# Filler matmuls on the tensor engine, before the recurrence and inside its steps, with a zero operand and its semaphore count

A Trainium2 kernel in raw Bass, reviewed for correctness before it was run.

## The reference

~~~python
import numpy as np
import jax
import jax.numpy as jnp
def _softmax(x, axis=-1):
    return jax.nn.softmax(x, axis=axis)
def _gelu(x):
    return jax.nn.gelu(x, approximate=True)
def _silu(x):
    return jax.nn.silu(x)
def _sigmoid(x):
    return jax.nn.sigmoid(x)
def _layernorm(x, axis=-1, eps=1e-05):
    m = jnp.mean(x, axis=axis, keepdims=True)
    v = jnp.var(x, axis=axis, keepdims=True)
    return (x - m) / jnp.sqrt(v + eps)
def _scatter_add(tgt, idx, src, axis=0):
    return tgt.at[idx].add(src)
def _segment_sum(src, seg, n):
    return jax.ops.segment_sum(src, seg, n)
kernel_name = 'mk_conv_seq_d1_conv_nhwc256_r2_4ada1e'
def setup_inputs(seed: int=0):
    np.random.seed(seed)
    _w = jnp.asarray
    def _rec_inputs():
        import jax
        import jax.numpy as jnp
        _gk = jax.random.key(seed)
        x = -0.0003929 + 0.9999 * jax.random.normal(jax.random.fold_in(_gk, 1), (16, 32, 32, 128), jnp.float32)
        return x
    x = _rec_inputs()
    def _L0_conv_setup():
        import jax, jax.numpy as jnp
        import numpy as np
        B, H, W, DIM = (16, 32, 32, 128)
        EXPAND = 2
        D_INNER = DIM * EXPAND
        HID = D_INNER // 2
        def _resize_linear_axis(x, out_size, axis):
            in_size = x.shape[axis]
            scale = in_size / out_size
            src = (jnp.arange(out_size, dtype=jnp.float32) + 0.5) * scale - 0.5
            src = jnp.clip(src, 0.0, in_size - 1)
            i0 = jnp.floor(src).astype(jnp.int32)
            i1 = jnp.minimum(i0 + 1, in_size - 1)
            w = src - i0.astype(jnp.float32)
            x0 = jnp.take(x, i0, axis=axis)
            x1 = jnp.take(x, i1, axis=axis)
            shape = [1] * x.ndim
            shape[axis] = out_size
            w = w.reshape(shape)
            return x0 * (1.0 - w) + x1 * w
        def _avgpool3_mean(g):
            s = jax.lax.reduce_window(g, 0.0, jax.lax.add, (1, 1, 3, 3), (1, 1, 1, 1), [(0, 0), (0, 0), (1, 1), (1, 1)])
            return (s / 9.0).mean(axis=(2, 3))
        def _gru_dir(xp, whh, bhh, reverse):
            hid = whh.shape[1]
            h0 = jnp.zeros((xp.shape[0], hid), xp.dtype)
            def step(h, xt):
                gh = h @ whh.T + bhh
                xr, xz, xn = jnp.split(xt, 3, axis=-1)
                hr, hz, hn = jnp.split(gh, 3, axis=-1)
                r = jax.nn.sigmoid(xr + hr)
                z = jax.nn.sigmoid(xz + hz)
                n = jnp.tanh(xn + r * hn)
                h_new = (1.0 - z) * n + z * h
                return (h_new, h_new)
            _, ys = jax.lax.scan(step, h0, jnp.swapaxes(xp, 0, 1), reverse=reverse)
            return jnp.swapaxes(ys, 0, 1)
        def _forward(x, ln_gamma, ln_beta, mlp_w1, mlp_b1, mlp_w2, mlp_b2, in_w, in_b, gru_wih_f, gru_whh_f, gru_bih_f, gru_bhh_f, gru_wih_b, gru_whh_b, gru_bih_b, gru_bhh_b, out_w, out_b):
            Bx, Hx, Wx, C = x.shape
            mu = x.mean(-1, keepdims=True)
            var = ((x - mu) ** 2).mean(-1, keepdims=True)
            xn = (x - mu) / jnp.sqrt(var + 1e-05) * ln_gamma + ln_beta
            gray = xn.mean(-1)[:, None]
            gp = jnp.pad(gray, ((0, 0), (0, 0), (1, 1), (1, 1)), mode='reflect')
            grad_h = jnp.abs(gp[:, :, :, 2:] - gp[:, :, :, :-2])
            grad_v = jnp.abs(gp[:, :, 2:, :] - gp[:, :, :-2, :])
            grad_h = _resize_linear_axis(grad_h, Hx, axis=2)
            grad_v = _resize_linear_axis(grad_v, Wx, axis=3)
            grad_d = (grad_h + grad_v) * 0.5
            grad_a = jnp.abs(grad_h - grad_v)
            scores = jnp.concatenate([_avgpool3_mean(g) for g in (grad_h, grad_v, grad_d, grad_a)], axis=1)
            h1 = jax.nn.relu(scores @ mlp_w1.T + mlp_b1)
            logits = h1 @ mlp_w2.T + mlp_b2
            probs = jax.nn.softmax(logits, axis=-1)
            idx = jnp.argmax(probs, axis=-1)
            seq_h = xn.reshape(Bx, Hx * Wx, C)
            seq_v = jnp.swapaxes(xn, 1, 2).reshape(Bx, Hx * Wx, C)
            seq = jnp.where((idx == 1)[:, None, None], seq_v, seq_h)
            z = seq @ in_w.T + in_b
            yf = _gru_dir(z @ gru_wih_f.T + gru_bih_f, gru_whh_f, gru_bhh_f, False)
            yb = _gru_dir(z @ gru_wih_b.T + gru_bih_b, gru_whh_b, gru_bhh_b, True)
            y = jnp.concatenate([yf, yb], axis=-1) @ out_w.T + out_b
            return x + y.reshape(Bx, Hx, Wx, C)
        ks = jax.random.split(jax.random.key(seed), 10)
        g = lambda i, shape, s=0.05: jax.random.normal(ks[i], shape, dtype=jnp.float32) * s
        return {'x': jax.random.normal(ks[0], (B, H, W, DIM), dtype=jnp.float32), 'ln_gamma': jnp.ones((DIM,), jnp.float32), 'ln_beta': jnp.zeros((DIM,), jnp.float32), 'mlp_w1': g(1, (32, 4), 0.3), 'mlp_b1': jnp.zeros((32,), jnp.float32), 'mlp_w2': g(2, (4, 32), 0.3), 'mlp_b2': jnp.zeros((4,), jnp.float32), 'in_w': g(3, (D_INNER, DIM)), 'in_b': jnp.zeros((D_INNER,), jnp.float32), 'gru_wih_f': g(4, (3 * HID, D_INNER)), 'gru_whh_f': g(5, (3 * HID, HID)), 'gru_bih_f': jnp.zeros((3 * HID,), jnp.float32), 'gru_bhh_f': jnp.zeros((3 * HID,), jnp.float32), 'gru_wih_b': g(6, (3 * HID, D_INNER)), 'gru_whh_b': g(7, (3 * HID, HID)), 'gru_bih_b': jnp.zeros((3 * HID,), jnp.float32), 'gru_bhh_b': jnp.zeros((3 * HID,), jnp.float32), 'out_w': g(8, (DIM, D_INNER)), 'out_b': jnp.zeros((DIM,), jnp.float32)}
    _L0_conv_all = _L0_conv_setup()
    _L0_conv_in = {k: v for k, v in _L0_conv_all.items() if k in ('ln_gamma', 'ln_beta', 'mlp_w1', 'mlp_b1', 'mlp_w2', 'mlp_b2', 'in_w', 'in_b', 'gru_wih_f', 'gru_whh_f', 'gru_bih_f', 'gru_bhh_f', 'gru_wih_b', 'gru_whh_b', 'gru_bih_b', 'gru_bhh_b', 'out_w', 'out_b')}
    del _L0_conv_all
    return {'x': x, 'L0_conv_ln_gamma': _L0_conv_in['ln_gamma'], 'L0_conv_ln_beta': _L0_conv_in['ln_beta'], 'L0_conv_mlp_w1': _L0_conv_in['mlp_w1'], 'L0_conv_mlp_b1': _L0_conv_in['mlp_b1'], 'L0_conv_mlp_w2': _L0_conv_in['mlp_w2'], 'L0_conv_mlp_b2': _L0_conv_in['mlp_b2'], 'L0_conv_in_w': _L0_conv_in['in_w'], 'L0_conv_in_b': _L0_conv_in['in_b'], 'L0_conv_gru_wih_f': _L0_conv_in['gru_wih_f'], 'L0_conv_gru_whh_f': _L0_conv_in['gru_whh_f'], 'L0_conv_gru_bih_f': _L0_conv_in['gru_bih_f'], 'L0_conv_gru_bhh_f': _L0_conv_in['gru_bhh_f'], 'L0_conv_gru_wih_b': _L0_conv_in['gru_wih_b'], 'L0_conv_gru_whh_b': _L0_conv_in['gru_whh_b'], 'L0_conv_gru_bih_b': _L0_conv_in['gru_bih_b'], 'L0_conv_gru_bhh_b': _L0_conv_in['gru_bhh_b'], 'L0_conv_out_w': _L0_conv_in['out_w'], 'L0_conv_out_b': _L0_conv_in['out_b']}
def reference(x, L0_conv_ln_gamma, L0_conv_ln_beta, L0_conv_mlp_w1, L0_conv_mlp_b1, L0_conv_mlp_w2, L0_conv_mlp_b2, L0_conv_in_w, L0_conv_in_b, L0_conv_gru_wih_f, L0_conv_gru_whh_f, L0_conv_gru_bih_f, L0_conv_gru_bhh_f, L0_conv_gru_wih_b, L0_conv_gru_whh_b, L0_conv_gru_bih_b, L0_conv_gru_bhh_b, L0_conv_out_w, L0_conv_out_b):
    import jax
    import jax.numpy as jnp
    def _L0_conv_ref(x, ln_gamma, ln_beta, mlp_w1, mlp_b1, mlp_w2, mlp_b2, in_w, in_b, gru_wih_f, gru_whh_f, gru_bih_f, gru_bhh_f, gru_wih_b, gru_whh_b, gru_bih_b, gru_bhh_b, out_w, out_b):
        import jax, jax.numpy as jnp
        import numpy as np
        B, H, W, DIM = (16, 32, 32, 128)
        EXPAND = 2
        D_INNER = DIM * EXPAND
        HID = D_INNER // 2
        def _resize_linear_axis(x, out_size, axis):
            in_size = x.shape[axis]
            scale = in_size / out_size
            src = (jnp.arange(out_size, dtype=jnp.float32) + 0.5) * scale - 0.5
            src = jnp.clip(src, 0.0, in_size - 1)
            i0 = jnp.floor(src).astype(jnp.int32)
            i1 = jnp.minimum(i0 + 1, in_size - 1)
            w = src - i0.astype(jnp.float32)
            x0 = jnp.take(x, i0, axis=axis)
            x1 = jnp.take(x, i1, axis=axis)
            shape = [1] * x.ndim
            shape[axis] = out_size
            w = w.reshape(shape)
            return x0 * (1.0 - w) + x1 * w
        def _avgpool3_mean(g):
            s = jax.lax.reduce_window(g, 0.0, jax.lax.add, (1, 1, 3, 3), (1, 1, 1, 1), [(0, 0), (0, 0), (1, 1), (1, 1)])
            return (s / 9.0).mean(axis=(2, 3))
        def _gru_dir(xp, whh, bhh, reverse):
            hid = whh.shape[1]
            h0 = jnp.zeros((xp.shape[0], hid), xp.dtype)
            def step(h, xt):
                gh = h @ whh.T + bhh
                xr, xz, xn = jnp.split(xt, 3, axis=-1)
                hr, hz, hn = jnp.split(gh, 3, axis=-1)
                r = jax.nn.sigmoid(xr + hr)
                z = jax.nn.sigmoid(xz + hz)
                n = jnp.tanh(xn + r * hn)
                h_new = (1.0 - z) * n + z * h
                return (h_new, h_new)
            _, ys = jax.lax.scan(step, h0, jnp.swapaxes(xp, 0, 1), reverse=reverse)
            return jnp.swapaxes(ys, 0, 1)
        def _forward(x, ln_gamma, ln_beta, mlp_w1, mlp_b1, mlp_w2, mlp_b2, in_w, in_b, gru_wih_f, gru_whh_f, gru_bih_f, gru_bhh_f, gru_wih_b, gru_whh_b, gru_bih_b, gru_bhh_b, out_w, out_b):
            Bx, Hx, Wx, C = x.shape
            mu = x.mean(-1, keepdims=True)
            var = ((x - mu) ** 2).mean(-1, keepdims=True)
            xn = (x - mu) / jnp.sqrt(var + 1e-05) * ln_gamma + ln_beta
            gray = xn.mean(-1)[:, None]
            gp = jnp.pad(gray, ((0, 0), (0, 0), (1, 1), (1, 1)), mode='reflect')
            grad_h = jnp.abs(gp[:, :, :, 2:] - gp[:, :, :, :-2])
            grad_v = jnp.abs(gp[:, :, 2:, :] - gp[:, :, :-2, :])
            grad_h = _resize_linear_axis(grad_h, Hx, axis=2)
            grad_v = _resize_linear_axis(grad_v, Wx, axis=3)
            grad_d = (grad_h + grad_v) * 0.5
            grad_a = jnp.abs(grad_h - grad_v)
            scores = jnp.concatenate([_avgpool3_mean(g) for g in (grad_h, grad_v, grad_d, grad_a)], axis=1)
            h1 = jax.nn.relu(scores @ mlp_w1.T + mlp_b1)
            logits = h1 @ mlp_w2.T + mlp_b2
            probs = jax.nn.softmax(logits, axis=-1)
            idx = jnp.argmax(probs, axis=-1)
            seq_h = xn.reshape(Bx, Hx * Wx, C)
            seq_v = jnp.swapaxes(xn, 1, 2).reshape(Bx, Hx * Wx, C)
            seq = jnp.where((idx == 1)[:, None, None], seq_v, seq_h)
            z = seq @ in_w.T + in_b
            yf = _gru_dir(z @ gru_wih_f.T + gru_bih_f, gru_whh_f, gru_bhh_f, False)
            yb = _gru_dir(z @ gru_wih_b.T + gru_bih_b, gru_whh_b, gru_bhh_b, True)
            y = jnp.concatenate([yf, yb], axis=-1) @ out_w.T + out_b
            return x + y.reshape(Bx, Hx, Wx, C)
        return _forward(x, ln_gamma, ln_beta, mlp_w1, mlp_b1, mlp_w2, mlp_b2, in_w, in_b, gru_wih_f, gru_whh_f, gru_bih_f, gru_bhh_f, gru_wih_b, gru_whh_b, gru_bih_b, gru_bhh_b, out_w, out_b)
    def _gn(v, G=32, eps=1e-05):
        B_, H_, W_, C_ = v.shape
        g = v.reshape(B_, H_, W_, G, C_ // G)
        m = jnp.mean(g, axis=(1, 2, 4), keepdims=True)
        s = jnp.var(g, axis=(1, 2, 4), keepdims=True)
        return ((g - m) / jnp.sqrt(s + eps)).reshape(v.shape)
    def _ln_c(v, eps=1e-06):
        m = jnp.mean(v, axis=-1, keepdims=True)
        s = jnp.var(v, axis=-1, keepdims=True)
        return (v - m) / jnp.sqrt(s + eps)
    def _ln_t(v, eps=1e-05):
        m = jnp.mean(v, axis=-1, keepdims=True)
        s = jnp.var(v, axis=-1, keepdims=True)
        return (v - m) / jnp.sqrt(s + eps)
    def _to_tokens(v):
        B_, H_, W_, C_ = v.shape
        return v.reshape(B_, H_ * W_, C_)
    def _from_tokens(t, like):
        return t.reshape(like.shape)
    x = _L0_conv_ref(x, L0_conv_ln_gamma, L0_conv_ln_beta, L0_conv_mlp_w1, L0_conv_mlp_b1, L0_conv_mlp_w2, L0_conv_mlp_b2, L0_conv_in_w, L0_conv_in_b, L0_conv_gru_wih_f, L0_conv_gru_whh_f, L0_conv_gru_bih_f, L0_conv_gru_bhh_f, L0_conv_gru_wih_b, L0_conv_gru_whh_b, L0_conv_gru_bih_b, L0_conv_gru_bhh_b, L0_conv_out_w, L0_conv_out_b)
    return x
_drawn_inputs = setup_inputs
def setup_inputs(seed=0):
    import zlib
    import numpy as np
    out = dict(_drawn_inputs(seed))
    spreads = {'L0_conv_ln_gamma': (1.0, 0.2),
     'L0_conv_ln_beta': (0.0, 0.271),
     'L0_conv_mlp_b1': (0.0, 0.1),
     'L0_conv_mlp_b2': (0.0, 0.1),
     'L0_conv_in_b': (0.0, 0.1),
     'L0_conv_gru_bih_f': (0.0, 0.1),
     'L0_conv_gru_bhh_f': (0.0, 0.287),
     'L0_conv_gru_bih_b': (0.0, 0.1),
     'L0_conv_gru_bhh_b': (0.0, 0.282),
     'L0_conv_out_b': (0.0, 0.1)}
    factors = {}
    for name, (base, spread) in spreads.items():
        noise = np.random.default_rng([zlib.crc32(name.encode()), seed]).standard_normal(out[name].shape)
        drawn = base * np.exp(spread * noise) if base else spread * noise
        out[name] = jnp.asarray(drawn.astype(out[name].dtype))
    for name, factor in factors.items():
        out[name] = (out[name] * factor).astype(out[name].dtype)
    return out
~~~

## The kernel before

This version passed the check below.

Parts that the change does not touch are left out, as marked.

~~~python
from contextlib import ExitStack
import concourse.bass as bass
from concourse import mybir
P = 128
B, H, WD, C = 16, 32, 32, 128
L = H * WD
DI = 2 * C
HID = 128
TB = 8
NBLK = L // TB
RING = 2 * TB
COLS = 2 * B
TPP = L // P
EDGE = 2 * TB
EARLY = 16
SLOTS = 4
JA = 1
N_PE = 14
BIG = 1.5 * 2.0 ** 12
NORM_MIN = 2.0 ** 5
TOP = 2.0 ** 14
EPS = 1e-5
F32 = mybir.dt.float32
BF16 = mybir.dt.bfloat16
F16 = mybir.dt.float16
I32 = mybir.dt.int32
ALU = mybir.AluOpType
ACT = mybir.ActivationFunctionType
AX = mybir.AxisListType.X
G_R, G_Z, G_N, G_HN = range(4)
C_IDENT = 0
C_LEFT = C_IDENT + P
C_LEFT_EDGE = C_LEFT + P
C_RIGHT = C_LEFT_EDGE + P
C_RIGHT_EDGE = C_RIGHT + P
C_DIFF = C_RIGHT_EDGE + P
C_RESIZE = C_DIFF + P
C_WEIGHTS = C_RESIZE + P
C_POOL = C_WEIGHTS + 3 * TPP
C_IND = C_POOL + 3 * TPP * 4
C_END = C_IND + 2 * P
def shape_constants():
    import numpy as np
    t = np.zeros((P, C_END), np.float32)
    t[:, C_IDENT:C_IDENT + P] = np.eye(P)
    resize = np.zeros((H, H))
    taps = np.zeros((WD, 3))
    edge = np.full(H, 3.0)
    edge[[0, H - 1]] = 2.0
    for i in range(H):
        src = min(max((i + 0.5) * (H + 2) / H - 0.5, 0.0), H + 1)
        lo = int(np.floor(src))
        w = src - lo
        for k, v in ((lo, 1.0 - w), (min(lo + 1, H + 1), w)):
            row = k - 1
            taps[i, row - i + 1] += v
            row = -row if row < 0 else (2 * (H - 1) - row if row > H - 1 else row)
            resize[row, i] += v
    pool_h = resize @ edge
    share = 1.0 / (9.0 * H * WD)
    per_row = P // H
    weights = t[:, C_WEIGHTS:C_WEIGHTS + 3 * TPP].reshape(P, 3, TPP)
    pool = np.zeros((P, 3, TPP, 4))
    for p in range(P):
        h, k = divmod(p, per_row)
        if k > 0:
            t[p - 1, C_LEFT + p] = 1.0
        else:
            t[p, C_LEFT_EDGE + p] = 1.0
        if k < per_row - 1:
            t[p + 1, C_RIGHT + p] = 1.0
        else:
            t[p, C_RIGHT_EDGE + p] = 1.0
        if 0 < h < H - 1:
            t[p + per_row, C_DIFF + p] = 1.0 / C
            t[p - per_row, C_DIFF + p] = -1.0 / C
        for h2 in range(H):
            t[p, C_RESIZE + h2 * per_row + k] = resize[h, h2] / C
        for j in range(TPP):
            w = k * TPP + j
            weights[p, :, j] = taps[w]
            pool[p, 0, j, 0] = pool_h[h] * edge[w] * share / C
            pool[p, 1, j, 1] = edge[h] * pool_h[w] * share
            pool[p, 0:2, j, 2] = 0.5 * pool[p, 0:2, j, 0:2].sum(-1)
            pool[p, 2, j, 3] = edge[h] * edge[w] * share
    t[:, C_WEIGHTS:C_WEIGHTS + 3 * TPP] = weights.reshape(P, 3 * TPP)
    t[:, C_POOL:C_POOL + 3 * TPP * 4] = pool.reshape(P, 3 * TPP * 4)
    ind = t[:, C_IND:C_IND + 2 * P].reshape(P, TB, 2, B)
    for part in range(3):
        for d in range(2):
            ind[3 * d + part, :, d, :] = 1.0
    t[:, C_IND:C_IND + 2 * P] = ind.reshape(P, 2 * P)
    return t
def build(nc, x, gamma, beta, w1t, b1, w2t, b2, in_w, in_b, wiht, whht, bih, bhh, outwt, out_b, consts, out):
    ctx = ExitStack()
    def sb(name, shape, dt=F32):
        return ctx.enter_context(nc.sbuf_tensor(name, shape, dt))
    def sem(name):
        return ctx.enter_context(nc.semaphore(name))
    seq = sb("seq", [P, B, L])
    big = sb("big", [P, L * B])
    seq_v = big[:, :].rearrange("c (b t) -> c b t", b=B)
    tiles = big[:, :].rearrange("p (k c) -> p k c", c=C)
    xin = sb("xin", [P, SLOTS, TPP, C])
    stats = sb("stats", [P, SLOTS, TPP, 6])
    moments = sb("moments", [P, SLOTS, TPP, 2])
    std = sb("std", [P, SLOTS, TPP])
    rstd = sb("rstd", [P, SLOTS, TPP])
    shift = sb("shift", [P, SLOTS, TPP])
    gamma_row = sb("gamma_row", [P, C])
    gray_rows = sb("gray_rows", [B, L])
    pick = sb("pick", [P, 2 * B - 1])
    gray = sb("gray", [P, B, TPP + 2])
    ones = sb("ones", [P, P])
    gb = sb("gb", [P, 2])
    eps = sb("eps", [P, 1])
    table = sb("table", [P, 1])
    con = sb("con", [P, C_END])
    ind = sb("ind", [6, 2 * P], BF16)
    inw = sb("inw", [P, DI // P, C])
    inb = sb("inb", [P, DI // P])
    wih = sb("wih", [P, 2, DI // P, 3 * HID])
    whh = sb("whh", [P, 2, 3 * HID])
    wsplit = sb("wsplit", [P, 3, 2, 3 * HID], F16)
    square = sb("square", [P, 2 * 3 * HID])
    sums = sb("sums", [P, 1])
    norm = sb("norm", [P, 2])
    scale = sb("scale", [P, 2])
    sk = sb("sk", [P, 2])
    usual = sb("usual", [1, 1], I32)
    wcomb = sb("wcomb", [P, 2, 3 * HID])
    outw = sb("outw", [P, 2, C])
    weighted = wih.rearrange("p d k m -> p (d k m)")[:, 0:TPP * C].rearrange("p (j c) -> p j c", c=C)
    bfold = sb("bfold", [P, 2, 3])
    bih_col = sb("bih_col", [P, 2, 3])
    bhh_col = sb("bhh_col", [P, 2, 3])
    bias_col = sb("bias_col", [P, 9])
    bias_bf = sb("bias_bf", [P, 3, 9], BF16)
    bias_part = sb("bias_part", [P, 9 * 3])
    bias6 = sb("bias6", [6, 4 * HID], BF16)
    obias = sb("obias", [3, C], BF16)
    ones3 = sb("ones3", [3, P], BF16)
    mlp1 = sb("mlp1", [4, 32])
    mlpb1 = sb("mlpb1", [32, 1])
    mlp2 = sb("mlp2", [32, 4])
    mlpb2 = sb("mlpb2", [P, 4])
    room = xin[:, 0].rearrange("p j c -> p (j c)")
    vert = room[:, 0:B * (TPP + 2)].rearrange("p (b j) -> p b j", b=B)
    wide = xin[:, 1].rearrange("p j c -> p (j c)").rearrange("p (k b j) -> p k b j", k=8, b=B)
    horiz, across = wide[:, 0], wide[:, 1]
    taps = wide[:, 2:5]
    turned_gap = wide[:, 5]
    scores = sb("scores", [4, B])
    hid1 = sb("hid1", [32, B])
    terms = sb("terms", [32, 4, B])
    lg = sb("lg", [P, 4, B])
    peak = sb("peak", [P, B])
    total_p = sb("total_p", [P, B])
    below = sb("below", [P, 3, B])
    mask = sb("mask", [P, B], I32)
    state = sb("state", [P, 2, RING + 1, 3 * B])
    drive = sb("drive", [P, 2, 3 * COLS])
    halves = sb("halves", [P, 2, 2, 2, B], F16)
    rpair = sb("rpair", [P, 2, 2 * COLS])
    gain = sb("gain", [P, 2, 3 * COLS])
    pair = [ctx.enter_context(nc.psum_tensor(f"bank{i}", [P, 1024], F32)) for i in range(4)]
    bank = [pair[i // 2][:, 512 * (i % 2):512 * (i % 2 + 1)] for i in range(8)]
    R, Z = bank[0:2], bank[2:4]
    NX = (bank[4:6], bank[6:8])
    Y = [R[q][:, 2 * P:4 * P] for q in range(2)]
    def candidate_of(q, e, d):
        return NX[q][d][:, 2 * P + 2 * B * e:2 * P + 2 * B * (e + 1)]
    w_in = sem("w_in")
    proj_in = sem("proj_in")
    whh_in = sem("whh_in")
    first_in = sem("first_in")
    x_in = [sem(f"x_in{q}") for q in range(SLOTS)]
    stats_set = sem("stats_set")
    moments_set = sem("moments_set")
    std_set = sem("std_set")
    rstd_set = sem("rstd_set")
    shift_set = sem("shift_set")
    xhat_act = sem("xhat_act")
    xhat_pool = sem("xhat_pool")
    raw_gray = sem("raw_gray")
    gray_sum = sem("gray_sum")
    gray_copied = sem("gray_copied")
    gray_turned = sem("gray_turned")
    select_rest = sem("select_rest")
    fold_set = sem("fold_set")
    link_g = sem("link_g")
    xT_set = sem("xT_set")
    seq_set = sem("seq_set")
    w_mm = sem("w_mm")
    link_v = sem("link_v")
    bias_split = sem("bias_split")
    bias_mm = sem("bias_mm")
    bias_rows = sem("bias_rows")
    cast_set = sem("cast_set")
    eps_set = sem("eps_set")
    gray_mm = sem("gray_mm")
    gray_set = sem("gray_set")
    halo_mm = sem("halo_mm")
    halo_set = sem("halo_set")
    diff_mm = sem("diff_mm")
    horiz_set = sem("horiz_set")
    vert_set = sem("vert_set")
    resize_mm = sem("resize_mm")
    gap_set = sem("gap_set")
    terms_set = sem("terms_set")
    high_set = sem("high_set")
    weights_set = sem("weights_set")
    scores_mm = sem("scores_mm")
    scores_set = sem("scores_set")
    hid_mm = sem("hid_mm")
    hid_set = sem("hid_set")
    logits_mm = sem("logits_mm")
    logits_set = sem("logits_set")
    exp_set = sem("exp_set")
    select_done = sem("select_done")
    init_done = sem("init_done")
    reset_pre = [sem(f"reset_pre{d}") for d in range(2)]
    update_pre = [sem(f"update_pre{d}") for d in range(2)]
    reset_and_hn = [sem(f"reset_and_hn{d}") for d in range(2)]
    update_ready = [sem(f"update_ready{d}") for d in range(2)]
    cand_pre = [sem(f"cand_pre{d}") for d in range(2)]
    state_ready = [sem(f"state_ready{d}") for d in range(2)]
    halves_ready = [sem(f"halves_ready{d}") for d in range(2)]
    drive_ready = [sem(f"drive_ready{d}") for d in range(2)]
    square_set = sem("square_set")
    norm_mm = sem("norm_mm")
    norm_set = sem("norm_set")
    scale_set = sem("scale_set")
    y_ready = sem("y_ready")
    y_used = sem("y_used")
    tile_in0 = sem("tile_in0")
    tile_in1 = sem("tile_in1")
    out_done = sem("out_done")
    tile_in = (tile_in0, tile_in1)
    x_tok = x.rearrange("b h w c -> b (h w) c")
    out_tok = out.rearrange("b h w c -> b (h w) c")
    x_part = x_tok.rearrange("b (p j) c -> b p (j c)", j=TPP)
    N_PARAM = 10
    N_PROJ = 4
    N_REC = 2
    N_FIRST = 4
    def xhat_slot(n):
        return n % SLOTS if n < B - 1 else (n + 1) % SLOTS
    def place(s, d):
        return s if d == 0 else TB - 1 - s
    def state_of(r, d):
        return state[:, d, r // TB * TB + place(r % TB, d), :].rearrange("p (n k) -> p n k", k=3)
    def thirds_of(t, e, d):
        return t[:, e, 3 * B * d:3 * B * (d + 1)].rearrange("p (n k) -> p n k", k=3)
    def tile_of(k):
        early = k if k < EARLY else k - (NBLK - 2 * EARLY)
        return xin[:, early // TPP, early % TPP, :] if min(k, NBLK - 1 - k) < EARLY else tiles[:, k, :]
    block = ctx.enter_context(nc.Block())
    @block.sync
    def _(sp):
        def load_image(n):
            if n >= SLOTS:
                sp.wait_ge(xT_set, n + (1 - SLOTS))
            sp.dma_start(xin[:, n % SLOTS].rearrange("p j c -> p (j c)"), x_part[n]).then_inc(x_in[n % SLOTS], 16)
        load_image(0)
        load_image(1)
        for dst, src in ((con[:, 0:P], consts[:, 0:P]), (gb[:, 0:1], gamma), (gb[:, 1:2], beta),
                         (gamma_row[:, :], gamma.rearrange("c a -> a c").to_broadcast((P, C)))):
            sp.dma_start(dst, src).then_inc(first_in, 16)
        for dst, src in ((inw[:, :, :], in_w.rearrange("(k p) c -> p k c", p=P)), (inb[:, :], in_b),
                         (wih[:, 0], wiht[0].rearrange("(k p) m -> p k m", p=P)),
                         (wih[:, 1], wiht[1].rearrange("(k p) m -> p k m", p=P))):
# ... lines 273 to 313 left out
    N_INIT = 15
    @block.gpsimd
    def _(g):
# ... lines 317 to 359 left out
        g.tensor_copy(bias_part[:, :].rearrange("p (n k) -> p k n", k=3), bias_bf[:, :, :]).then_inc(bias_split, 1)
        g.tensor_copy(ind[:, :], con[0:6, C_IND:C_IND + 2 * P]).then_inc(cast_set, 1)
    @block.scalar
    def _(act):
# ... lines 364 to 435 left out
                for d in range(2):
                    at = place(s, d) * COLS + d * B
                    act.wait_ge(reset_pre[d], turn)
                    act.activation(rpair[:, e, 2 * B * d:2 * B * (d + 1)].rearrange("p (n k) -> p n k", k=2)[:, :, 1],
                                   R[q][:, at:at + B], ACT.Sigmoid, scale=inverse).then_inc(reset_and_hn[d], 1)
                    act.wait_ge(update_pre[d], turn)
                    act.activation(thirds_of(gain, e, d)[:, :, 1],
                                   Z[q][:, at:at + B], ACT.Sigmoid, scale=negative).then_inc(update_ready[d], 1)
                    act.wait_ge(cand_pre[d], turn)
                    act.activation(thirds_of(drive, e, d)[:, :, 0],
                                   candidate_of(q, e, d).rearrange("p (n k) -> p n k", k=2)[:, :, 1],
                                   ACT.Tanh, scale=negative).then_inc(drive_ready[d], 1)
        def recurrence(inverse, negative):
            for i in range(L // RING):
                body(i * RING, inverse, negative)
        is_usual = act.value_load(usual[0:1, 0:1], min_val=0, max_val=1)
        with act.If(is_usual == 1):
            recurrence(NORM_MIN / TOP, -NORM_MIN / TOP)
        with act.Else():
            recurrence(scale[:, 0:1], scale[:, 1:2])
    @block.tensor
    def _(pe):
        identity = con[:, C_IDENT:C_IDENT + P]
        def one(out, w, m, start=True):
            return nc.tensor.matmul(out, w, m, start=start, stop=True, skip_group_check=True)
        def transposes(n):
            pe.wait_ge(xhat_pool, n + 1)
            pe.wait_ge(xhat_act, n + 1)
            if n >= 2:
                pe.wait_ge(seq_set, 2 * n - 2)
            for j in range(TPP):
                ins = nc.tensor.transpose(pair[n % 2][:, j * P:(j + 1) * P], xin[:, xhat_slot(n), j, :], identity)
            ins.then_inc(xT_set, 1)
        def gray_image(n):
            pe.wait_ge(seq_set, 2 * n + 1)
            for k in range(2):
                ins = one(bank[4 + k][0:B, :], pick[:, B - 1 - n:2 * B - 1 - n], seq[:, n, 512 * k:512 * (k + 1)], start=(n == 0))
            ins.then_inc(gray_mm, 1)
        def products(d, k):
            return nc.tensor.matmul(bank[6 + d][:, 0:3 * HID], inw[:, k, :], wih[:, d, k, :],
                                    start=(k == 0), stop=(k == DI // P - 1), skip_group_check=True)
        def folded(d, g):
            for k in range(DI // P):
                ins = nc.tensor.matmul(bank[6 + d][:, 3 * HID + g:3 * HID + g + 1],
                                       wih[:, d, k, g * HID:(g + 1) * HID], inb[:, k:k + 1],
                                       start=False, stop=(k == DI // P - 1), skip_group_check=True)
            return ins
        pe.wait_ge(first_in, 16 * N_FIRST)
        for n in range(B):
            transposes(n)
            if n == 1:
                pe.wait_ge(init_done, N_INIT)
            if 0 < n < N_PE:
                gray_image(n - 1)
            if n == N_PE - 1:
                gray_image(n)
            if n < 2:
                pe.wait_ge(proj_in, 16 * N_PROJ)
                for k in range(DI // P):
                    products(n, k)
            if 2 <= n < 4:
                for g in range(3):
                    ins = folded(n - 2, g)
                if n == 3:
                    ins.then_inc(w_mm, 1)
            if n == 6:
                pe.wait_ge(square_set, 1)
                one(bank[6][:, 500:501], ones[:, :], sums[:, :], start=False).then_inc(norm_mm, 1)
            if n == N_PE:
                pe.wait_ge(gray_copied, 1)
                for j in range(TPP):
                    ins = nc.tensor.transpose(bank[4][:, j * B:(j + 1) * B], gray_rows[:, j::TPP], con[0:B, C_IDENT:C_IDENT + B])
                ins.then_inc(gray_turned, 1)
        def matrix(at):
            return con[:, at:at + P]
        halo = bank[5][:, 0:2 * B].rearrange("p (e b) -> p e b", e=2)
        across_v = bank[5][:, P:P + B * (TPP + 2)]
        across_h = bank[4][:, 2 * P:3 * P]
        pe.wait_ge(w_in, 16 * N_PARAM)
        pe.wait_ge(gray_sum, 1)
        pe.wait_ge(gray_set, 1)
        one(halo[:, 0, :], matrix(C_LEFT), gray[:, :, TPP])
        one(halo[:, 0, :], matrix(C_LEFT_EDGE), gray[:, :, 2], start=False)
        one(halo[:, 1, :], matrix(C_RIGHT), gray[:, :, 1])
        one(halo[:, 1, :], matrix(C_RIGHT_EDGE), gray[:, :, TPP - 1], start=False).then_inc(halo_mm, 1)
        pe.wait_ge(halo_set, 1)
        one(across_v, matrix(C_DIFF), gray[:, :, :].rearrange("p b j -> p (b j)")).then_inc(diff_mm, 1)
        pe.wait_ge(horiz_set, 1)
        one(across_h, matrix(C_RESIZE), horiz.rearrange("p b j -> p (b j)")).then_inc(resize_mm, 1)
        def pooled(which, values, first=False):
            for j in range(TPP):
                at = C_POOL + (which * TPP + j) * 4
                ins = one(bank[2][0:4, 0:B], con[:, at:at + 4], values[:, :, j], start=first and j == 0)
            return ins
        pe.wait_ge(seq_set, 2 * B)
        pooled(0, horiz, first=True)
        pe.wait_ge(vert_set, 1)
        pooled(1, vert[:, :, 1:TPP + 1])
        pe.wait_ge(bias_split, 1)
        for g in range(4):
            nc.tensor.transpose(bank[0][0:6, g * HID:(g + 1) * HID], bias_part[:, 6 * g:6 * g + 6], identity)
        nc.tensor.transpose(bank[1][0:3, 0:C], bias_part[:, 24:27], identity).then_inc(bias_mm, 1)
        pe.wait_ge(gap_set, 1)
        pooled(2, turned_gap).then_inc(scores_mm, 1)
        pe.wait_ge(scores_set, 1)
        one(bank[3][0:32, 0:B], mlp1[:, :], scores[:, :]).then_inc(hid_mm, 1)
        pe.wait_ge(terms_set, 1)
        one(bank[3][:, P:P + 4 * B], ones[0:32, :], terms[:, :, :].rearrange("k c b -> k (c b)")).then_inc(logits_mm, 1)
        pe.wait_ge(fold_set, 3)
        def mm(o, w, m, start=False):
            return nc.tensor.matmul(o, w, m, start=start, stop=True, skip_group_check=True)
        def nx(q, d):
            return NX[q][d][:, 0:2 * P].rearrange("p (s b k) -> p s b k", s=TB, k=2)
        def gate(banks, q):
            return banks[q][:, 0:TB * COLS].rearrange("p (s d b) -> p s d b", s=TB, d=2)
        def fill_bias(q, which):
            bk = (R if which == G_R else Z)[q]
            return mm(bk[:, 0:2 * TB * B], bias6[:, which * HID:(which + 1) * HID], ind[:, :], start=True)
        def fill_bias_half(q, which, d):
            k = 0 if which == G_HN else 1
            return mm(nx(q, d)[:, :, :, k], bias6[:, which * HID:(which + 1) * HID],
                      ind[:, :].rearrange("p (s d b) -> p s d b", s=TB, d=2)[:, :, d, :],
                      start=(which == G_HN))
        def fill_input(q, kblk, g, d):
            kk = kblk if d == 0 else NBLK - 1 - kblk
            src = seq[:, :, kk * TB:(kk + 1) * TB].rearrange("c b s -> c s b")
            w = wcomb[:, d, g * HID:(g + 1) * HID]
            if g == G_N:
                return mm(nx(q, d)[:, :, :, 1], w, src)
            return mm(gate(R if g == G_R else Z, q)[:, :, d, :], w, src)
        FILL_BIAS = [(fill_bias, G_R), (fill_bias_half, G_HN, 0), (fill_bias, G_Z), (fill_bias_half, G_HN, 1),
                     None, (fill_bias_half, G_N, 0), (fill_bias_half, G_N, 1), None]
        FILL_INPUT = [None, None, (G_R, 0), (G_R, 1), (G_Z, 0), (G_Z, 1), (G_N, 0), (G_N, 1)]
        def project(q, d, start=False):
            h = state[:, d, q * TB:(q + 1) * TB, :].rearrange("p s (b k) -> p (s b) k", k=3)[:, :, 1]
            return mm(Y[q][:, d * C:(d + 1) * C], h, outw[:, d, :], start=start)
        def output_bias(q):
            return mm(Y[q][:, 0:C], ones3[:, :], obias[:, :])
        def step(base, r, d):
            q, s, e = r // TB, r % TB, r % 2
            low, high = halves[:, 1 - e, d, 0, :], halves[:, 1 - e, d, 1, :]
            at = place(s, d)
            out_of = {G_R: gate(R, q)[:, at, d, :], G_Z: gate(Z, q)[:, at, d, :], G_N: nx(q, d)[:, at, :, 0]}
            def run(g, parts):
                for k, h in parts:
                    ins = mm(out_of[g], wsplit[:, k, d, g * HID:(g + 1) * HID], h)
                return ins
            if base + r > 0:
                pe.wait_ge(halves_ready[d], base + r)
            o, others = 1 - d, base + (r + d)
            alone = isinstance(base, int) and base + r + d == 0
            if not alone:
                pe.wait_ge(reset_and_hn[o], 2 * others)
            parts = ((0, high), (1, high), (2, low))
            run(G_R, parts).then_inc(reset_pre[d], 1)
            run(G_N, parts).then_inc(reset_and_hn[d], 1)
            if not alone:
                pe.wait_ge(update_ready[o], others)
            run(G_Z, parts).then_inc(update_pre[d], 1)
        def body(base, kblk, last=False):
            for r in range(RING):
                q, s = r // TB, r % TB
                filling = not (last and q == 1)
                done = kblk + q - 1
                step(base, r, 0)
                if filling and FILL_BIAS[s] is not None:
                    fill, *what = FILL_BIAS[s]
                    fill(1 - q, *what)
                if s == 4 and done >= 0:
                    output_bias(1 - q).then_inc(y_ready, 1)
                step(base, r, 1)
                if s == 0 and done >= 0:
                    if done > 0:
                        pe.wait_ge(y_used, 2 * done)
                    project(1 - q, 0, start=not filling)
                if s == 1 and done >= 0:
                    project(1 - q, 1)
                if filling and FILL_INPUT[s] is not None:
                    fill_input(1 - q, kblk + (q + 1), *FILL_INPUT[s])
        pe.wait_ge(bias_rows, 1)
        pe.wait_ge(cast_set, 2)
        pe.wait_ge(weights_set, 2)
        pe.wait_ge(init_done, N_INIT)
        for g in (G_R, G_Z):
            fill_bias(0, g)
        for g in (G_HN, G_N):
            for d in range(2):
                fill_bias_half(0, g, d)
        pe.wait_ge(select_done, 1)
        for g in (G_R, G_N, G_Z):
            fill_input(0, 0, g, 0)
        for g in (G_R, G_N, G_Z):
            fill_input(0, 0, g, 1)
        for i in range(L // RING - 1):
            body(i * RING, i * 2)
        body(L - RING, NBLK - 2, last=True)
        for d in range(2):
            pe.wait_ge(state_ready[d], L)
        pe.wait_ge(y_used, 2 * (NBLK - 1))
        project(1, 0, start=True)
        project(1, 1)
        output_bias(1).then_inc(y_ready, 1)
    @block.vector
    def _(dve):
        v = nc.vector
        links = [0]
        def link(ins):
            links[0] += 1
            ins.then_inc(link_v, 1)
            dve.wait_ge(link_v, links[0])
        v.memset(ones3[:, :], 1.0).then_inc(cast_set, 1)
        v.memset(eps[:, :], EPS).then_inc(eps_set, 1)
        def statistics(n):
            q = n % SLOTS
            dve.wait_ge(x_in[q], 16 * (n // SLOTS) + 16)
            for j in range(TPP):
                ins = v.bn_stats(out=stats[:, q, j, :], in_=xin[:, q, j, :])
            ins.then_inc(stats_set, 1)
            dve.wait_ge(stats_set, n + 1)
            for j in range(TPP):
                ins = v.bn_aggr(out=moments[:, q, j, :], in_=stats[:, q, j, :])
            ins.then_inc(moments_set, 1)
        def scales(n):
            q = n % SLOTS
            dve.wait_ge(std_set, n + 1)
            v.reciprocal(rstd[:, q, :], std[:, q, :]).then_inc(rstd_set, 1)
            dve.wait_ge(rstd_set, n + 1)
            dve.wait_ge(moments_set, n + 1)
            v.scalar_tensor_tensor(out=shift[:, q, :], in0=moments[:, q, :, 0], scalar=-1.0, in1=rstd[:, q, :],
                                   op0=ALU.mult, op1=ALU.mult).then_inc(shift_set, 1)
        def raw_gray_sums(n):
            q = n % SLOTS
            dve.wait_ge(moments_set, n + 1)
            for j in range(TPP):
                ins = v.scalar_tensor_tensor(out=weighted[:, j, :], in0=xin[:, q, j, :], scalar=moments[:, q, j, 0:1],
                                             in1=gamma_row[:, :], op0=ALU.subtract, op1=ALU.mult,
                                             accum_out=gray[:, n, 1 + j:2 + j])
            ins.then_inc(raw_gray, 1)
        def weight_scale():
            dve.wait_ge(norm_set, 1)
            link(v.tensor_scalar(norm[:, 0:1], norm[:, 0:1], NORM_MIN, None, ALU.max))
            link(v.tensor_scalar(norm[:, 1:2].bitcast(I32), norm[:, 0:1].bitcast(I32), 0x7F800000, None, ALU.bitwise_and))
            v.tensor_scalar(scale[:, 0:1], norm[:, 1:2], 1.0 / TOP, None, ALU.mult)
            link(v.tensor_scalar(scale[:, 1:2], norm[:, 1:2], -1.0 / TOP, None, ALU.mult))
            v.reciprocal(sk[:, :], scale[:, :])
            v.tensor_scalar(usual[:, :], norm[0:1, 1:2], NORM_MIN, None, ALU.is_le).then_inc(scale_set, 1)
        for n in range(B):
            statistics(n)
            if n == N_PE:
                dve.wait_ge(first_in, 16 * N_FIRST)
                dve.wait_ge(w_mm, 1)
                raw_gray_sums(n)
            scales(n)
            if n == 8:
                weight_scale()
        dve.wait_ge(raw_gray, 1)
        raw_gray_sums(B - 1)
        dve.wait_ge(raw_gray, B - N_PE)
        v.tensor_tensor(gray[:, N_PE:B, 1:TPP + 1], gray[:, N_PE:B, 1:TPP + 1], rstd[:, N_PE % SLOTS:N_PE % SLOTS + B - N_PE, :],
                        ALU.mult).then_inc(gray_sum, 1)
        dve.wait_ge(gray_turned, 1)
        v.tensor_copy(gray[:, 0:N_PE, 1:TPP + 1],
                      bank[4][:, 0:TPP * B].rearrange("p (j b) -> p b j", b=B)[:, 0:N_PE, :]).then_inc(gray_set, 1)
        def absolute(dst, src):
            return v.scalar_tensor_tensor(out=dst, in0=src, scalar=-1.0, in1=src, op0=ALU.mult, op1=ALU.max)
        dve.wait_ge(halo_mm, 1)
        v.tensor_copy(gray[:, :, 0::TPP + 1].rearrange("p b e -> p e b"),
                      bank[5][:, 0:2 * B].rearrange("p (e b) -> p e b", e=2)).then_inc(halo_set, 1)
        dve.wait_ge(halo_set, 1)
        link(v.tensor_tensor(across, gray[:, :, 2:TPP + 2], gray[:, :, 0:TPP], ALU.subtract))
        absolute(horiz, across).then_inc(horiz_set, 1)
        dve.wait_ge(diff_mm, 1)
        link(v.tensor_copy(vert[:, :, :], bank[5][:, P:P + B * (TPP + 2)].rearrange("p (b j) -> p b j", b=B)))
        absolute(vert, vert).then_inc(vert_set, 1)
        dve.wait_ge(vert_set, 1)
        for k in range(3):
            tap = con[:, C_WEIGHTS + k * TPP:C_WEIGHTS + (k + 1) * TPP].unsqueeze(1).to_broadcast([P, B, TPP])
            ins = v.tensor_tensor(taps[:, k], vert[:, :, k:k + TPP], tap, ALU.mult)
        link(ins)
        link(v.tensor_tensor(taps[:, 0], taps[:, 0], taps[:, 1], ALU.add))
        link(v.tensor_tensor(taps[:, 0], taps[:, 0], taps[:, 2], ALU.add))
        dve.wait_ge(resize_mm, 1)
        link(v.tensor_tensor(across, bank[4][:, 2 * P:3 * P].rearrange("p (b j) -> p b j", b=B), taps[:, 0], ALU.subtract))
        absolute(turned_gap, across).then_inc(gap_set, 1)
        dve.wait_ge(high_set, 1)
        v.scalar_tensor_tensor(out=wsplit[:, 1].rearrange("p d n -> p (d n)"), in0=whh[:, :, :].rearrange("p d n -> p (d n)"),
                               scalar=sk[:, 0:1], in1=wsplit[:, 0].rearrange("p d n -> p (d n)"),
                               op0=ALU.mult, op1=ALU.subtract).then_inc(weights_set, 1)
        dve.wait_ge(scores_mm, 1)
        v.tensor_copy(scores[:, :], bank[2][0:4, 0:B]).then_inc(scores_set, 1)
        dve.wait_ge(hid_mm, 1)
        link(v.tensor_scalar(hid1[:, :], bank[3][0:32, 0:B], mlpb1[:, 0:1], 0.0, ALU.add, ALU.max))
        v.tensor_tensor(terms[:, :, :], hid1[:, :].unsqueeze(1).to_broadcast([32, 4, B]),
                        mlp2[:, :].unsqueeze(2).to_broadcast([32, 4, B]), ALU.mult).then_inc(terms_set, 1)
        dve.wait_ge(logits_mm, 1)
        link(v.tensor_tensor(lg[:, :, :], bank[3][:, P:P + 4 * B].rearrange("p (c b) -> p c b", c=4),
                             mlpb2[:, :].unsqueeze(2).to_broadcast([P, 4, B]), ALU.add))
        link(v.tensor_reduce(peak[:, :], lg[:, :, :].rearrange("p c b -> p b c"), AX, ALU.max))
        v.tensor_tensor(lg[:, :, :], lg[:, :, :], peak[:, :].unsqueeze(1).to_broadcast([P, 4, B]), ALU.subtract).then_inc(logits_set, 1)
        dve.wait_ge(exp_set, 1)
        link(v.tensor_reduce(total_p[:, :], lg[:, :, :].rearrange("p c b -> p b c"), AX, ALU.add))
        link(v.reciprocal(total_p[:, :], total_p[:, :]))
        link(v.tensor_tensor(lg[:, :, :], lg[:, :, :], total_p[:, :].unsqueeze(1).to_broadcast([P, 4, B]), ALU.mult))
        v.tensor_tensor(below[:, 0, :], lg[:, 0, :], lg[:, 1, :], ALU.is_lt)
        link(v.tensor_tensor(below[:, 1, :], lg[:, 2, :], lg[:, 3, :], ALU.max))
        link(v.tensor_tensor(below[:, 2, :], below[:, 1, :], lg[:, 1, :], ALU.is_le))
        link(v.tensor_tensor(mask[:, :], below[:, 0, :], below[:, 2, :], ALU.mult))
        dve.wait_ge(seq_set, 2 * B)
        def select(t0, t1):
            return v.copy_predicated(seq[:, :, t0:t1], mask[:, :].unsqueeze(2).to_broadcast([P, B, t1 - t0]),
                                     seq_v[:, :, t0:t1])
        select(0, EDGE)
        select(L - EDGE, L).then_inc(select_done, 1)
        dve.wait_ge(init_done, N_INIT)
        def add_output(j, d):
            dve.wait_ge(y_ready, j + 1)
            dve.wait_ge(tile_in[j % 2], min(32 * (j // 2 + 1), 8 * NBLK))
            kk = j if d == 0 else NBLK - 1 - j
            t = tile_of(kk)
            v.tensor_tensor(t, Y[j % 2][:, d * C:(d + 1) * C], t, ALU.add).then_inc(y_used, 1)
        def candidate(base, r, d):
            q, s, e = r // TB, r % TB, r % 2
            turn = base + (r + 1)
            at = place(s, d) * 2 * B
            dve.wait_ge(reset_and_hn[d], 2 * turn)
            v.tensor_tensor_scan(candidate_of(q, e, d),
                                 rpair[:, e, 2 * B * d:2 * B * (d + 1)], NX[q][d][:, at:at + 2 * B], 0.0,
                                 ALU.mult, ALU.add).then_inc(cand_pre[d], 1)
        def new_state(base, r, d):
            e, cols = r % 2, slice(3 * B * d, 3 * B * (d + 1))
            ring = r // TB * TB + place(r % TB, d)
            turn = base + (r + 1)
            dve.wait_ge(drive_ready[d], 2 * turn - 1)
            if turn == 1:
                dve.wait_ge(update_ready[d], turn)
            v.tensor_tensor_scan(state[:, d, ring, :], gain[:, e, cols], drive[:, e, cols], 0.0,
                                 ALU.mult, ALU.subtract).then_inc(state_ready[d], 1)
        def split_state(base, r, d):
            e = r % 2
            new = state_of(r, d)
            dve.wait_ge(state_ready[d], base + (r + 1))
            slot = r // TB * TB + place(r % TB, d)
# ... lines 778 to 786 left out
        SELECT_AT = (0, 1, 2, 3, 4, 6)
        SHARE = (0, 10, 20, 31)
# ... lines 789 to 792 left out
        def body(base, kblk):
            for r in range(RING):
                q, s = r // TB, r % TB
                candidate(base, r, 0)
                if base + r > 0:
                    hold_state(base, r, 0)
                if s in (5, 7) and kblk + q > 0:
                    add_output(kblk + q - 1, (s - 5) // 2)
                if kblk + q < EARLY and s in SELECT_AT:
                    ins = select_piece(kblk + q, SELECT_AT.index(s))
                    if kblk + q == EARLY - 1 and s == SELECT_AT[-1]:
                        ins.then_inc(select_rest, 1)
                new_state(base, r, 0)
# ... lines 806 to 816 left out
def kernel(x, L0_conv_ln_gamma, L0_conv_ln_beta, L0_conv_mlp_w1, L0_conv_mlp_b1, L0_conv_mlp_w2, L0_conv_mlp_b2,
# ... lines 818 to 840 left out
    for name, a in arrays.items():
        a = np.ascontiguousarray(a)
        fed[f"in_{name}"] = a
        aps.append(nc.dram_tensor(f"in_{name}", a.shape, mybir.dt.from_np(a.dtype), kind="ExternalInput").ap())
    aps.append(nc.dram_tensor("out", (B, H, WD, C), F32, kind="ExternalOutput").ap())
# ... lines 846 to 849 left out
~~~

## The change

The recurrence leaves the tensor engine idle between short matmuls, so its clock can fall back to the slow rate. The change fills those gaps with matmuls whose stationary operand `nought` is all zeros. They accumulate zero onto the reset-gate columns of the bank being prepared for the next block, so the numbers do not change. More fillers run before the first step and during the first block, where there is no output projection yet, and `cast_set` is raised to cover the new memset.

~~~diff
--- before.py
+++ after.py
@@ -138,8 +138,9 @@
     bias_bf = sb("bias_bf", [P, 3, 9], BF16)
     bias_part = sb("bias_part", [P, 9 * 3])
     bias6 = sb("bias6", [6, 4 * HID], BF16)
     obias = sb("obias", [3, C], BF16)
+    nought = sb("nought", [6, P], BF16)
     ones3 = sb("ones3", [3, P], BF16)
     mlp1 = sb("mlp1", [4, 32])
     mlpb1 = sb("mlpb1", [32, 1])
     mlp2 = sb("mlp2", [32, 4])
@@ -562,8 +563,11 @@
             w = wcomb[:, d, g * HID:(g + 1) * HID]
             if g == G_N:
                 return mm(nx(q, d)[:, :, :, 1], w, src)
             return mm(gate(R if g == G_R else Z, q)[:, :, d, :], w, src)
+        def keep_busy(q, columns):
+            mm(R[q][:, 0:columns], nought[:, :], ind[:, 0:columns])
+        KEEP_BUSY = (0, P, 0, P, P, P, P, 2 * P)
         FILL_BIAS = [(fill_bias, G_R), (fill_bias_half, G_HN, 0), (fill_bias, G_Z), (fill_bias_half, G_HN, 1),
                      None, (fill_bias_half, G_N, 0), (fill_bias_half, G_N, 1), None]
         FILL_INPUT = [None, None, (G_R, 0), (G_R, 1), (G_Z, 0), (G_Z, 1), (G_N, 0), (G_N, 1)]
         def project(q, d, start=False):
@@ -600,8 +604,10 @@
                 step(base, r, 0)
                 if filling and FILL_BIAS[s] is not None:
                     fill, *what = FILL_BIAS[s]
                     fill(1 - q, *what)
+                if filling and KEEP_BUSY[s] > 0:
+                    keep_busy(1 - q, KEEP_BUSY[s])
                 if s == 4 and done >= 0:
                     output_bias(1 - q).then_inc(y_ready, 1)
                 step(base, r, 1)
                 if s == 0 and done >= 0:
@@ -609,16 +615,21 @@
                         pe.wait_ge(y_used, 2 * done)
                     project(1 - q, 0, start=not filling)
                 if s == 1 and done >= 0:
                     project(1 - q, 1)
+                if done < 0 and s < 2:
+                    for k in range(3):
+                        keep_busy(1 - q, 2 * P)
                 if filling and FILL_INPUT[s] is not None:
                     fill_input(1 - q, kblk + (q + 1), *FILL_INPUT[s])
         pe.wait_ge(bias_rows, 1)
-        pe.wait_ge(cast_set, 2)
+        pe.wait_ge(cast_set, 3)
         pe.wait_ge(weights_set, 2)
         pe.wait_ge(init_done, N_INIT)
-        for g in (G_R, G_Z):
-            fill_bias(0, g)
+        fill_bias(0, G_R)
+        for k in range(14):
+            keep_busy(0, 2 * P)
+        fill_bias(0, G_Z)
         for g in (G_HN, G_N):
             for d in range(2):
                 fill_bias_half(0, g, d)
         pe.wait_ge(select_done, 1)
@@ -643,8 +654,9 @@
             links[0] += 1
             ins.then_inc(link_v, 1)
             dve.wait_ge(link_v, links[0])
         v.memset(ones3[:, :], 1.0).then_inc(cast_set, 1)
+        v.memset(nought[:, :], 0.0).then_inc(cast_set, 1)
         v.memset(eps[:, :], EPS).then_inc(eps_set, 1)
         def statistics(n):
             q = n % SLOTS
             dve.wait_ge(x_in[q], 16 * (n // SLOTS) + 16)
~~~

## The check

The check is the build for the chip, then a run in the instruction-level simulator with its race detector on. The run must end, and the outputs must be finite and agree with the reference within bounds. The ways it can end:

A. it passes
B. a data race: two accesses to the same memory (SBUF, PSUM or DRAM) that nothing orders, a PSUM bank conflict among them
C. a semaphore race: a wait that different increments can meet, or an increment or clear that is not ordered with a wait and can change what the wait sees
D. deadlock or hang: instructions wait on each other for ever, whether the build finds the cycle, the simulator stops, or the run times out
E. NaN or inf turns up in an output or on the way
F. wrong values: finite, but they differ from the reference by more than the check allows
G. a read of memory that was never written or still holds another tile's data, or an access out of bounds
H. the build refuses the kernel: no space, an operand or instruction that the hardware rules do not allow, or a check of the builder such as low-precision accumulation
I. the chip stops the program with an error

## The review, before the run

**Operands.** `nought` is [6, 128] bf16 and `ind[:, 0:columns]` is [6, 128 or 256] bf16. This is the same shape pair that `fill_bias` already uses with `bias6`. The output is 128 partitions by at most 256 fp32 columns, inside one bank. `nought` adds 256 bytes per partition. The declared tensors come to about 190 KiB against about 208 KiB usable, so it fits.

**Semaphore.** `cast_set` now gets `ones3` (DVE), `nought` (DVE) and `ind` (GpSimd), which is three. `pe.wait_ge(cast_set, 3)` needs all of them, so no subset can satisfy it. No filler raises a semaphore, so every other count in the recurrence is unchanged. No new wait is added, and the one whose count is raised needs only a DVE memset that is issued before any DVE wait, so no new cycle can form.

**Values and written bits.** Each filler uses `start=False`.
- In the prologue it follows `fill_bias(0, G_R)`, which starts the group and writes columns 0:256 of `R[0]`.
- In the body, `KEEP_BUSY[0]` is 0. The first filler on `R[1 - q]` therefore comes after `fill_bias(1 - q, G_R)` at s = 0, which also writes columns 0:256.
- The extra fillers under `done < 0 and s < 2` also follow that fill.
- In the last half-block `filling` is false, so no filler runs there.

So zero is added to finite, written data. The `Y` columns 256:512 are not touched, and no bits are cleared.

**Readers of the gate columns.** ACT last reads `R[1 - q]` at s = 7 of the previous block. `step` at s = 0 waits for `reset_and_hn[o]` at `2 * others` before anything goes into that bank. Fillers at s = 1, 3 and 4 are safe: they precede `output_bias(1 - q).then_inc(y_ready, 1)` in PE order, and DVE reads `Y` only after `y_ready`. Prologue fillers on `R[0]` come after `bias_rows`, with no reader active.

**The other tenant of the bank.** `Y = [R[q][:, 2 * P:4 * P] ...]`, so `Y[1 - q]` shares a 2 KiB bank with the reset gate that the fillers write. All four quadrants are used on both sides. DVE reads it in `add_output(kblk + q - 1, (s - 5) // 2)` at s = 5 and s = 7. With `kblk` even, `j % 2` equals `1 - q`, which is exactly the filler's bank.

In the old code every PE write to `R[1 - q]` ended with `output_bias` at s = 4: bias at 0, projections at 0 and 1, inputs at 2 and 3. The bank was then quiet while DVE drained `Y`. Now `KEEP_BUSY` is P at s = 5 and 6, and 2P at s = 7.

Working s = 5, for any block with `done >= 0`:
- PE runs `step(base, r, 0)`, then `keep_busy(1 - q, P)`.
- Before the filler PE has waited for `halves_ready[0]` at base + r, `reset_and_hn[1]` at 2(base + r) and `update_ready[1]` at base + r, with r = 8q + 5. All of these come from the step at s = 4 or earlier, so none follows DVE's `add_output` of s = 5.
- DVE reaches that `add_output` after `candidate(base, r, 0)`, which waits for `reset_and_hn[0]`. PE's share of that count comes from the G_N run, ahead of G_Z and the filler.
- `y_ready` was raised at s = 4, also ahead of the filler.

So neither access is ordered before the other. The same holds at s = 7 with 256 columns. The s = 6 filler is ordered: the s = 5 add precedes `new_state`, on which the next `halves_ready` depends, and the s = 7 add follows a later G_N.

Disjoint columns do not help. The Trainium skill's "PSUM — Partial Sum Buffer" page says a TensorE write and a VectorE read of one bank and quadrant collide even at different columns. The older code respects this: `pe.wait_ge(reset_and_hn[o], 2 * others)` protects the other direction's columns only because they share a bank.

The first exposure is kblk = 0, q = 1, s = 5, where `done` is 0. It recurs in every later block that still fills.

**Least trusted place:** the entries of `KEEP_BUSY` at s = 5 and s = 7 against `add_output`. A pass would require the detector to ignore bank sharing, or to judge only by simulated times that happen not to meet.

Chances: A 0.14, B 0.78, C 0.01, D 0.01, E 0.01, F 0.02, G 0.01, H 0.01, I 0.01.

Forecast: B.

## The result

The version failed with a data race.

~~~text
PsumBankConflict: PSUM bank conflict (core 0): DVE READ(bank0) and the earlier PE WRITE(bank0) both use PSUM bank 0, partitions 0-31, and nothing orders them: the earlier instruction is PE instruction #526 and engine DVE is only synchronized with PE instructions through #524. Two engines may not access one 2048-byte PSUM bank within the same 32-partition quadrant at the same time, reads included and whether or not their bytes overlap (here partitions 0-127 on PE and 0-127 on DVE): the bank is one single-ported RAM per partition and the hardware does not arbitrate. On trn2 the NEFF runs to completion and NRT reports TRAINIUM_NC_ERROR_TYPE_PSUM_COLLISION (NRT_EXEC_COMPLETED_WITH_ERR, code 1004), a colliding read can return corrupted data and a colliding Activation or DVE write is mostly dropped; measured for every pairing of a PE write, an Activation read or write and a DVE read or write in one block, clean across quadrants and across banks. Order the two with a semaphore wait, or put them on different banks. (neuron-cc's scheduler fences such pairs, in a pass concourse does not run; Tile serializes the accesses to each PSUM bank.)
Prior Instruction I-26134 :  PE Matmult out=[dt.float32@bank0_set:[[1024, 128], [1, 128]]] in=[dt.bfloat16@ind_set:[[256, 6], [1, 128]], dt.bfloat16@nought_set:[[128, 6], [1, 128]]] start_tensor_calc=False stop_tensor_calc=True tile_size=(32, 128) tile_position=(0, 0) 
Current Instruction I-53839 : DVE TensorTensor wait:S[tile_in0]>=32 out=[dt.float32@xin_set:[[4096, 128], [1, 128]]] in=[dt.float32@bank0_set+256:[[1024, 128], [1, 128]], dt.float32@xin_set:[[4096, 128], [1, 128]]] op=AluOpType.add  update:S[y_used]++1
~~~

## The repair

A later version passed the same check. Against the failing version:

~~~diff
--- before.py
+++ after.py
@@ -559,20 +559,20 @@
                       start=(which == G_HN))
         def fill_input(q, kblk, g, d):
             kk = kblk if d == 0 else NBLK - 1 - kblk
             src = seq[:, :, kk * TB:(kk + 1) * TB].rearrange("c b s -> c s b")
             w = wcomb[:, d, g * HID:(g + 1) * HID]
             if g == G_N:
                 return mm(nx(q, d)[:, :, :, 1], w, src)
             return mm(gate(R if g == G_R else Z, q)[:, :, d, :], w, src)
         def keep_busy(q, columns):
-            mm(R[q][:, 0:columns], nought[:, :], ind[:, 0:columns])
-        KEEP_BUSY = (0, P, 0, P, P, P, P, 2 * P)
+            mm(Z[q][:, 0:columns], nought[:, :], ind[:, 0:columns])
+        KEEP_BUSY = (0, 0, 0, P, P, P, P, 2 * P)
         FILL_BIAS = [(fill_bias, G_R), (fill_bias_half, G_HN, 0), (fill_bias, G_Z), (fill_bias_half, G_HN, 1),
                      None, (fill_bias_half, G_N, 0), (fill_bias_half, G_N, 1), None]
         FILL_INPUT = [None, None, (G_R, 0), (G_R, 1), (G_Z, 0), (G_Z, 1), (G_N, 0), (G_N, 1)]
         def project(q, d, start=False):
             h = state[:, d, q * TB:(q + 1) * TB, :].rearrange("p s (b k) -> p (s b) k", k=3)[:, :, 1]
             return mm(Y[q][:, d * C:(d + 1) * C], h, outw[:, d, :], start=start)
         def output_bias(q):
             return mm(Y[q][:, 0:C], ones3[:, :], obias[:, :])
         def step(base, r, d):
@@ -612,29 +612,29 @@
                 step(base, r, 1)
                 if s == 0 and done >= 0:
                     if done > 0:
                         pe.wait_ge(y_used, 2 * done)
                     project(1 - q, 0, start=not filling)
                 if s == 1 and done >= 0:
                     project(1 - q, 1)
                 if done < 0 and s < 2:
                     for k in range(3):
-                        keep_busy(1 - q, 2 * P)
+                        mm(R[1 - q][:, 0:2 * P], nought[:, :], ind[:, :])
                 if filling and FILL_INPUT[s] is not None:
                     fill_input(1 - q, kblk + (q + 1), *FILL_INPUT[s])
         pe.wait_ge(bias_rows, 1)
         pe.wait_ge(cast_set, 3)
         pe.wait_ge(weights_set, 2)
         pe.wait_ge(init_done, N_INIT)
         fill_bias(0, G_R)
+        fill_bias(0, G_Z)
         for k in range(14):
             keep_busy(0, 2 * P)
-        fill_bias(0, G_Z)
         for g in (G_HN, G_N):
             for d in range(2):
                 fill_bias_half(0, g, d)
         pe.wait_ge(select_done, 1)
         for g in (G_R, G_N, G_Z):
             fill_input(0, 0, g, 0)
         for g in (G_R, G_N, G_Z):
             fill_input(0, 0, g, 1)
         for i in range(L // RING - 1):
~~~

## Which parts matter

Each of these was run through the same check:

- only the part of the repair at lines 568 to 569 (from `mm(R[q][:, 0:columns], nought[:, :], ind[:, 0:columns])`) of the failing version: passed the check
- only the part of the repair at lines 621 to 621 (from `keep_busy(1 - q, 2 * P)`) of the failing version: failed with a data race, as before
- only the part of the repair at lines 629 to 631 (from `for k in range(14):`) of the failing version: failed with a data race, as before

## Why

**The fault.** `Y = [R[q][:, 2 * P:4 * P] for q in range(2)]` puts the output-projection columns in the same 2 KiB bank as the reset gate. The change adds `mm(R[q][:, 0:columns], nought[:, :], ind[:, 0:columns])`, called with bank `1 - q`. `KEEP_BUSY` is non-zero at s = 5, 6 and 7. DVE drains `Y` from that same bank with `add_output` at s = 5 and s = 7.

**The trip.** The DVE instruction reads `bank0_set+256`, which is `Y[0]` with d = 0. It waits for `tile_in0` at 32, which `min(32 * (j // 2 + 1), 8 * NBLK)` gives for j = 0. So this is `add_output(0, 0)`: kblk = 0, q = 1, s = 5.

**The numbers.** Take the PE block's matmuls and transposes, counted from 1.
- Everything before the prologue: 218.
- Prologue: 20 (six bias fills and 14 fillers). First input fills: 6. Total 244.
- Steps r = 0 to 12, 18 matmuls each: 234. Total 478.
- Fills and fillers of q = 0: 24. Those of q = 1, s = 0 to 4, with projections and output bias: 13. Total 515.
- `step(base, 13, 0)`: nine more, ending at #524, the last G_Z matmul, which raises `update_pre[0]`.
- `fill_bias_half` for G_N is #525, and `keep_busy(1 - q, P)` is #526.

These are the tool's two numbers. DVE is ordered after #524, presumably through `update_ready[0]` in `hold_state`, whose body is left out. Nothing carries DVE as far as #526: the filler raises no semaphore, and no PE increment after #524 is waited for by DVE before this add, since the tool has DVE synchronized only through #524. In the other direction, PE's waits before #526 concern step 12 or earlier, so they do not follow this `add_output`. The columns are disjoint (0:128 against 256:384), but the rule is per bank and quadrant.

Before the change, the last PE write to that bank in the half-block was `output_bias`, which raises `y_ready`. DVE's wait on `y_ready` therefore ordered the whole bank. The fillers at s = 5, 6 and 7 come after `output_bias`, outside that order.

**The repair.** Lines 568 to 569 alone passed, so they decide. They make two edits, and no run separates them. By reading, `R[q]` becoming `Z[q]` is the cure: removing the s = 1 entry leaves the s = 5 filler where it was. In the code printed, `Z[1 - q]` has no other tenant during the recurrence: PE alone writes it while it is being prepared, and ACT reads it in the next block. The conflict is gone, not hidden.

Entry 1 becoming 0 fits the move, since `fill_bias` for G_Z comes only at s = 2.

**What does not matter for this failure.** Line 621 alone writes the same `R[1 - q]` fillers as before. Lines 629 to 631 alone only reorder the prologue. Both still failed. Together with both edits of lines 568 to 569, they keep every filler behind the `start=True` fill of its bank. The passing run without them shows that this check did not need that: an earlier filler leaves old data plus zero where the written bit is set, or zero where it is clear, and the later `start=True` fill overwrites either.

**Not settled.** The tool stopped at the first conflict. That the s = 7 filler also races is a reading of the code. Keeping `R` and clearing only the late entries of `KEEP_BUSY` is not run. Whether entry 1 had to become 0 is not run separately.

## On a chip

It can do harm: the tool message and the Trainium skill's "PSUM — Partial Sum Buffer" page both say that a PE write and a VectorE read of one bank and quadrant at the same time, even in disjoint columns, raise `PSUM_COLLISION`. The run then ends with status 1004, and the colliding read, here the projection added into the output tile, can be wrong. Whether the two accesses really overlap in time on a chip for this kernel is not shown.

## The review in hindsight

The review was right, and the letter matched. The deciding step was to look for the bank's second tenant: "so `Y[1 - q]` shares a 2 KiB bank with the reset gate that the fillers write". It then compared when PE used to stop writing that bank (s = 4) with when DVE reads it (s = 5 and 7). Its predicted first exposure, kblk = 0, q = 1, s = 5, is the one the tool's operands identify.

One detail was short. The review took DVE's latest tie to PE as the G_N run through `reset_and_hn[0]`. The tool has DVE synchronized through #524, which by count is the last G_Z matmul. The wait that gives this is probably in `hold_state`, which is left out, so this is no fault of the review. The filler is still two instructions later.

The review closed the first-block and prologue fillers as safe. No run above contradicts that: the repair keeps the first-block fillers on `R[1 - q]`, and that version passed.

## What to carry to other kernels

When filler or warm-up matmuls are added, list every tenant of the target PSUM bank, not only the columns written. The Trainium skill's "PSUM — Partial Sum Buffer" page makes the conflict a matter of bank and quadrant. If a consumer's semaphore was raised by the last PE write to the bank, any PE write added after it escapes that ordering, even one that adds zero. Aim such work at a bank that no other engine touches in that window, check that the other engines' accesses to it before and after the window are ordered with the added writes by semaphores, and check that its first fill comes earlier.
